# A change to a kernel

A Trainium2 kernel in raw Bass. Each change is traced through the code before it is run; then its result is given, and at the end why.

## The inputs

From the reference program:

~~~python
kernel_name = 'mk_conv_attn_hybrid_d2_conv_nhwc768_r4_8cf580'
~~~

The reference program's inputs, by name, type and shape:

~~~text
x: float32 [4, 16, 16, 192]
L0_conv_in_proj_w: float32 [192, 192]
L0_conv_conv_w: float32 [96, 1, 3, 3]
L0_conv_conv_b: float32 [96]
L0_conv_x_proj_w: float32 [4, 44, 96]
L0_conv_dt_projs_w: float32 [4, 96, 12]
L0_conv_dt_projs_b: float32 [4, 96]
L0_conv_A_logs: float32 [384, 16]
L0_conv_Ds: float32 [384]
L0_conv_out_norm_g: float32 [96]
L0_conv_out_norm_b: float32 [96]
L0_conv_out_proj_w: float32 [192, 96]
L1_attn_w_qkv: float32 [576, 192]
L1_attn_b_qkv: float32 [576]
L1_attn_w_proj: float32 [192, 192]
L1_attn_b_proj: float32 [192]
L1_attn_projection: float32 [64, 16]
L1_ffn_Wq: float32 [192, 192]
L1_ffn_bq: float32 [192]
L1_ffn_Wk: float32 [192, 192]
L1_ffn_bk: float32 [192]
L1_ffn_Wv: float32 [192, 192]
L1_ffn_bv: float32 [192]
L1_ffn_Wr: float32 [192, 12]
L1_ffn_br: float32 [12]
L1_ffn_Wo: float32 [192, 192]
L1_ffn_bo: float32 [192]
L1_ffn_ln_g: float32 [192]
L1_ffn_ln_b: float32 [192]
~~~

## The kernel

This version passes the check below. Parts that the changes do not touch are left out, as marked.

~~~python
from contextlib import ExitStack
import concourse.bass as bass
from concourse import mybir
F32 = mybir.dt.float32
BF16 = mybir.dt.bfloat16
ALU = mybir.AluOpType
ACT = mybir.ActivationFunctionType
AX_X = mybir.AxisListType.X
P = 128
IMAGES, SIDE, CH = 4, 16, 192
L = SIDE * SIDE
HALVES = 2
IMG = IMAGES // HALVES
TOK = IMG * L
TILES = TOK // P
CK = CH // 2
DI, NS, RANK, DIRS = 96, 16, 12, 4
GRP = P // NS
UNITS = DI // GRP
CHUNK = 32
CHUNKS = DI // CHUNK
PER_CHUNK = CHUNK // GRP
XROWS = RANK + 2 * NS
GN_SIZE = CH // 32
HEADS, HD, FEAT, TOPK = 12, 16, 64, 6
HPC = CK // HD
PAIRS = HEADS // 2
KERNEL_EPS = 0.001
PER_ROUND = TOPK // 2
# ... lines 30 to 42 stand in the diff
ONES = 13
BEHIND = (0, 0, 0, 6)
FIRST_STEP = 4
ADD_Y = 3
Z_GATED = 2
ACC_ROWS = IMG * (SIDE + 2) - 2
SCANS = HALVES * DIRS
SLOT_COUNT = SCANS * UNITS
# ... lines 51 to 66 left out
def side_work():
    beside = [[] for _ in range(SLOT_COUNT)]
    for at, step in FRONT_BESIDE:
        beside[at].append((step, 1))
    for i, step in enumerate(WEIGHT_STEPS):
        beside[WEIGHTS_FIRST + 2 * i].append((step, 0))
    steps = ATTN_STEPS + FFN_STEPS
    done, ready = [0, 0], [DIRS * UNITS + FIRST_STEP, DIRS * UNITS + FIRST_STEP + 1]
    for u in range(DIRS * UNITS, SLOT_COUNT):
# ... lines 76 to 88 left out
    at = {step: i for i, step in enumerate(steps)}
    done += [0, 0]
    rest = []
    while min(done) < len(steps):
        for n in range(IMAGES):
# ... lines 94 to 97 left out
            rest.append((steps[done[n]], n))
            done[n] += 1
    return beside, rest
def products(step, n):
    if step in NO_PRODUCT:
        return []
    if step in WEIGHT_STEPS:
# ... lines 105 to 107 left out
    if step in HEAD_STEPS:
# ... lines 109 to 111 left out
def preparing(u, at):
    n = (u - at) // UNITS + 1
    if u == max(0, at + SECOND_LATER - (at > PRE_INP)):
        return 1
    return n if (u - at) % UNITS == 0 and 1 < n < SCANS else None
def ring_plan():
    beside, rest = side_work()
    names = ["w_in", "gm0", "w_xp", "w_dt", "gv0", "w_alog", "xh0_0", "xh1_0", "w_fold", "gm1", "z_0", "gv1", "d0"]
    for u in range(SLOT_COUNT):
        if preparing(u, PRE_RAW):
            names.append(f"d{preparing(u, PRE_RAW)}")
# ... lines 123 to 125 left out
    for item in rest:
        names += products(*item)
    plan, held, turn = {}, [0] * FINAL_RING, 0
    for i, name in enumerate(names):
# ... lines 130 to 137 left out
def hybrid_kernel(nc, x, in_proj_w, conv_w, conv_b, x_proj_w, dt_w, dt_b, A_logs, Ds, norm_g, norm_b, out_proj_w,
# ... lines 139 to 142 left out
    with ExitStack() as ctx:
        ctx.enter_context(nc.allow_non_contiguous_dma(reason="small parameter vectors"))
        def sb(name, shape, dt=F32):
            return ctx.enter_context(nc.sbuf_tensor(name, shape, dt))
        def shared(name, *tenants):
            def words(shape, dt):
                n = 1
                for d in shape[1:]:
                    n *= d
                return n * (2 if dt == BF16 else 4) // 4
            room = sb(name, [P, max(sum(words(*t) for t in tenant) for tenant in tenants)])
            views = []
            for tenant in tenants:
                at = 0
                for shape, dt in tenant:
                    ap = room[0:shape[0], at:at + words(shape, dt)]
                    at += words(shape, dt)
                    if dt == BF16:
                        ap = ap.bitcast(BF16)
                    dims = "abcde"[:len(shape) - 1]
                    if len(dims) > 1:
                        ap = ap.rearrange(f"p ({' '.join(dims)}) -> p {' '.join(dims)}",
                                          **{d: shape[1 + i] for i, d in enumerate(dims)})
                    views.append(ap)
# ... lines 167 to 177 stand in the diff
        cw = sb("cw", [DI, 9])
        cb = sb("cb", [DI, 2])
        dtb = sb("dtb", [DI, DIRS])
        dsk = sb("dsk", [DI, DIRS])
        gb = sb("gb", [P, 3, CH])
# ... lines 183 to 187 left out
        band = sb("band", [P, 2 * DI - GRP])
        spread = sb("spread", [DI, PER_CHUNK, P], BF16)
# ... lines 190 to 193 left out
        a_log = sb("a_log", [P, DIRS * UNITS])
        a_neg = sb("a_neg", [P, DIRS * UNITS])
# ... lines 196 to 201 left out
        qkvw, pjw, fw, kp = shared("room_a", [([CK, 6, CH + 1], F32), ([CK, 2, CH + 1], F32), ([CK, 3, 2, CH], F32)],
                                   [([P, TILES, HEADS * FEAT], F32)])
        xnT, irep, prep, pmask, qp = shared(
            "room_b", [([CK, 2, HALVES * TOK], F32), ([FEAT, HPC, FEAT], F32), ([FEAT, HPC, HD], F32), ([CK, HPC, FEAT], F32)],
            [([P, PAIRS, TOK], F32)])
        valr = sb("valr", [1, IMG, 3 * HEADS, HD])
        acc, opw, hn = shared("room_e", [([DI, ACC_ROWS, SIDE], F32), ([CK, 2, DI], F32)], [([P, TILES, CH], F32)])
        inT, dtT, yn, gt, eq = shared("room_f", [([CK, 2, CH], F32), ([RANK, DIRS, DI], F32)],
                                      [([P, TILES, DI], F32), ([1, HEADS, HEADS], F32), ([1, HEADS, HEADS], F32)])
        inw, xpw, dtw, alog, ze, tn = shared("room_h", [([DI, 2, CH], F32), ([XROWS, DIRS, DI], F32), ([DI, DIRS, RANK], F32),
# ... lines 212 to 218 stand in the diff
        fq = [sb("fq0", [CK, 2, L])]
        fk = [sb(f"fk{i}", [CK, L]) for i in range(IMG)]
        fv = [sb(f"fv{i}", [P, 2, TOPK, 2 * HD]) for i in range(IMG)]
        wsv = [sb(f"wsv{i}", [CK + 1, 2, CK]) for i in range(IMG)]
        wos = [sb(f"wos{i}", [CK + 1, CH]) for i in range(IMG)]
        xpad, wsel1 = shared("room_w", [([DI, IMG, SIDE + 2, SIDE + 2], F32)], [([CK + 1, 2, 3, CK], F32)])
        wsel = [sb("wsel0", [CK + 1, 2, 3, CK]), wsel1]
        pbd, cT0 = shared("room_j", [([CK, HPC * FEAT], F32)], [([CK + 1, L], F32)])
        cT = [cT0, sb("cT1", [CK + 1, L])]
        b_rep = sb("b_rep", [P, 2, TOK])
        c_rep = sb("c_rep", [P, 2, TOK])
        pre_w = sb("pre_w", [DI, DIRS, DI + 2 * NS])
        bc = sb("bc", [P, TOK])
        spl = sb("spl", [DI, TOK])
# ... lines 233 to 241 stand in the diff
        xs = xs_room[0:DI]
        later = xs_room[:, 0, 1:DIRS, :].rearrange("p k t -> p (k t)")
        fq.append(xs_room[0:CK, 0, 0, :].rearrange("p (c l) -> p c l", c=2))
        n = TILES * CH
        ao = later[:, 0:n].rearrange("p (t c) -> p t c", t=TILES)
# ... lines 247 to 258 left out
        decay = sb("decay", [P, SLOTS, IMG, L])
        state = sb("state", [P, STATE_SLOTS, TOK])
        outp = sb("outp", [P, SLOTS, TOK])
        y_sum = sb("y_sum", [DI, TOK])
# ... lines 263 to 265 left out
        tT = sb("tT", [CK + 1, 2, TOK])
# ... lines 267 to 273 left out
        rank = sb("rank", [1, IMG, HEADS])
        val = sb("val", [1, IMG, 3, HEADS])
        msum = sb("msum", [1, IMG, HEADS])
        col = sb("col", [CK, 3, 2, IMG])
        hot = sb("hot", [CK, 2, 2, IMG, TOPK])
# ... lines 279 to 295 stand in the diff
        free = [sem(f"s_free{i}") for i in range(FINAL_RING)]
        beside, rest = side_work()
        def fetched(eng, name):
            eng.wait_ge(S["filled"], ring[name][0] + 1)
        def reuse(eng, name):
# ... lines 301 to 303 left out
        def taken(eng, name):
            eng.wait_ge(freed(name), ring[name][2] + 1)
# ... lines 306 to 313 left out
        block = ctx.enter_context(nc.Block())
        @block.sync
        def _(sp):
            for h in range(HALVES):
                sp.dma_start(x_tok[:, h * TILES:(h + 1) * TILES, :], x_d[:, h * TILES:(h + 1) * TILES, :]).then_inc(S["x"][h], 16)
            sp.dma_start(inw[:], in_proj_w.rearrange("(o p) c -> p o c", p=DI)).then_inc(S["w_in"], 16)
            sp.dma_start(xpw[:], x_proj_w.rearrange("k r c -> r k c")).then_inc(S["w_xp"], 16)
            sp.dma_start(dtw[:], dt_w.rearrange("k c r -> c k r")).then_inc(S["w_xp"], 16)
            sp.dma_start(alog[:], A_logs.rearrange("(g c) n -> g (c n)", c=GRP)).then_inc(S["w_alog"], 16)
            sp.dma_start(cw[:], conv_w.rearrange("c a y x -> c (a y x)")).then_inc(S["w_small"], 16)
            sp.dma_start(cb[:, 0:1], conv_b.rearrange("(c a) -> c a", a=1)).then_inc(S["w_small"], 16)
            sp.dma_start(dtb[:], dt_b.rearrange("k c -> c k")).then_inc(S["w_small"], 16)
            sp.dma_start(dsk[:], Ds.rearrange("(k c) -> c k", c=DI)).then_inc(S["w_small"], 16)
            sp.dma_start(opw[:], out_proj_w.rearrange("(o p) c -> p o c", p=CK)).then_inc(S["w_op"], 16)
            for i, v in enumerate((norm_g, norm_b)):
                sp.dma_start(gb[:, 0, i * DI:(i + 1) * DI], v.rearrange("(a c) -> a c", a=1).to_broadcast([P, DI])).then_inc(S["w_gb"], 16)
            for i, v in enumerate((ln_g, ln_b)):
                sp.dma_start(gb[:, 1 + i, :], v.rearrange("(a c) -> a c", a=1).to_broadcast([P, CH])).then_inc(S["w_gb"], 16)
            sp.dma_start(qkvw[:, :, 0:CH], w_qkv.rearrange("(o p) c -> p o c", p=CK)).then_inc(S["w_qkv"], 16)
            sp.dma_start(qkvw[:, :, CH], b_qkv.rearrange("(o p) -> p o", p=CK)).then_inc(S["w_qkv"], 16)
            sp.dma_start(proj[:], projection).then_inc(S["w_qkv"], 16)
            sp.dma_start(pjw[:, :, 0:CH], w_proj.rearrange("(o p) c -> p o c", p=CK)).then_inc(S["w_proj"], 16)
            sp.dma_start(pjw[:, :, CH], b_proj.rearrange("(o p) -> p o", p=CK)).then_inc(S["w_proj"], 16)
            for i, (w, b) in enumerate(((Wq, bq), (Wk, bk), (Wv, bv))):
                sp.dma_start(fw[:, i, :, :], w.rearrange("(o p) c -> p o c", p=CK)).then_inc(S["w_ffn"], 16)
                sp.dma_start(fT[:, i, :, CH], b.rearrange("(o p) -> p o", p=CK)).then_inc(S["w_ffn"], 16)
            sp.dma_start(wr[0:CK, :, :], Wr.rearrange("(o p) c -> p o c", p=CK)).then_inc(S["w_wo"], 16)
            sp.dma_start(wr[CK:CK + 1, 1, :], br.rearrange("(a c) -> a c", a=1)).then_inc(S["w_wo"], 16)
# ... lines 342 to 366 stand in the diff
                sp.dma_start(out_d[:, 2 * n:2 * n + 2, :], res[:, 2 * b:2 * b + 2, :]).then_inc(S["outd"][b], 16)
            for b in range(IMG):
                sp.wait_ge(S["outd"][b], 16 * HALVES)
        @block.gpsimd
        def _(pool):
# ... lines 372 to 376 left out
            g.memset(spread[:], 0.0).then_inc(S["zeroed"], 1)
# ... lines 378 to 384 left out
            at = NS * (DI - GRP)
# ... lines 386 to 389 left out
            g.affine_select(out=band[:], in_=band[:], pattern=[[-NS, 2 * DI - GRP]], compare_op=ALU.is_ge,
# ... lines 391 to 396 left out
            g.affine_select(out=band[:], in_=band[:], pattern=[[NS, 2 * DI - GRP]], compare_op=ALU.is_ge,
                            fill=0.0, base=NS - 1 - at, channel_multiplier=-1).then_inc(S["const"], 1)
            g.memset(neg_half[:], -0.5).then_inc(S["const"], 1)
            g.memset(xpad[:], 0.0).then_inc(S["const"], 1)
            def inv_sqrt(dst, src, ready, count, done):
                pool.wait_ge(S[ready], count)
                g.tensor_tensor(dst, src, neg_half[0:dst.shape[0], 0:dst.shape[1]], ALU.pow).then_inc(S[done], 1)
            pool.wait_ge(S["const"], 8)
            sel_s = spread[:].rearrange("p q (c n) -> p q c n", n=NS)
            for part in range(3):
                g.affine_select(out=sel_s, in_=sel_s, pattern=[[-GRP, PER_CHUNK], [-1, GRP], [0, NS]],
                                compare_op=ALU.not_equal, fill=1.0, base=-CHUNK * part,
                                channel_multiplier=1).then_inc(S["const2"], 1)
                pool.wait_ge(S["const2"], part + 1)
# ... lines 411 to 420 left out
            def orders(h):
                if h:
                    taken(pool, f"conv_{h}")
# ... lines 424 to 426 left out
                rows = xs[:, h, 0, :].rearrange("p (b l) -> p b l", b=IMG)
# ... lines 428 to 430 left out
                g.tensor_copy(xs[:, h, 2, :].rearrange("p (b l) -> p b l", b=IMG), rows[:, :, ::-1]).then_inc(S["xs"], 1)
                for b in range(IMG):
                    g.tensor_copy(xs[:, h, 3, b * L:(b + 1) * L].rearrange("p (x y) -> p x y", x=SIDE),
                                  grid[:, b, ::-1, ::-1]).then_inc(S["xs"], 1)
            def series(n):
                pool.wait_ge(S["sp_exp"], n + 1)
                pool.wait_ge(S["sp_max"], n)
# ... lines 438 to 454 stand in the diff
                g.tensor_tensor(outp[:, u % SLOTS, :], state[:, u % STATE_SLOTS, :], c_rep[:, n % 2, :],
                                ALU.mult).then_inc(S["outp"], 1)
            def side(step, n):
                h, b = n // IMG, n % IMG
# ... lines 459 to 461 left out
                for at, (tag, where) in enumerate((("y", "yT"), ("t", "o"), ("u", "p"), ("r", "fo"))):
# ... lines 463 to 469 left out
                    g.tensor_tensor(res[:, ts, :], res[:, ts, :], x_tok[:, 2 * n:2 * n + 2, :], ALU.add).then_inc(S["fin"], 1)
            orders(0)
            for u in range(SLOT_COUNT):
                if u > 0:
# ... lines 474 to 484 stand in the diff
            for item in beside[SLOT_COUNT - LAG]:
                side(*item)
            for item in rest:
                side(*item)
        @block.scalar
        def _(act):
            a = nc.scalar
            def evac(name, *copies):
                fetched(act, name)
                for dst, src in copies:
                    ins = a.copy(dst, src)
# ... lines 496 to 498 left out
            src = bank("w_xp")[0:DI, 0:DIRS * XROWS].rearrange("p (k r) -> p k r", k=DIRS)
            evac("w_xp", (pre_w[:, :, DI:], src[:, :, RANK:]))
            evac("w_dt", (dtT[:].rearrange("p a b -> p (a b)"), bank("w_dt")[0:RANK, 0:DIRS * DI]))
            def group_normed(h, b):
                for c in range(2):
                    s = 4 * h + 2 * c + b
                    a.activation(xnT[:, c, h * TOK + b * L:h * TOK + (b + 1) * L],
                                 gn_banks[2 * h + c][0:CK, b * L:(b + 1) * L],
                                 ACT.Identity, bias=gbi[:, s:s + 1], scale=grs[:, s:s + 1]).then_inc(S["xn"], 1)
            def front(step, h):
# ... lines 509 to 513 left out
                if step == "z":
                    src = bank(f"z_{h}")[:, 0:TILES * DI].rearrange("p (t c) -> p t c", t=TILES)
                    fetched(act, f"z_{h}")
                    a.copy(z[:, h, :, :], src).then_inc(S["z_kept"], 1)
                    if h:
                        act.wait_ge(S["gate_s"], h)
                    a.activation(ze[:], src, ACT.Exp, scale=-1.0).then_inc(freed(f"z_{h}"), 1)
                    taken(act, f"z_{h}")
# ... lines 522 to 543 left out
            taken(act, "w_alog")
            a.activation(a_neg[:], a_log[:], ACT.Exp).then_inc(S["a_exp"], 1)
# ... lines 546 to 558 left out
            def weights(step):
                if step == "w_out":
                    evac("w_out", (outT[:], bank("w_out")[0:DI, 0:CH]))
                elif step[:4] == "w_qk":
                    i, rc, c = (int(d) for d in step[4:])
                    rows, n = CK + c, HPC * FEAT
                    dst = qw[0:rows, c, rc * n:(rc + 1) * n] if i == 0 else kvw[0:rows, c, rc, 0:n]
                    evac(step, (dst, bank(step)[0:rows, 0:n]))
                elif step in ("w_v", "w_proj"):
                    srcs = bank(step)[:, 0:2 * CH].rearrange("p (c o k) -> p c o k", c=2, o=2)
                    dsts = [kvw[0:CK + c, c, :, HPC * FEAT:] if step == "w_v" else
                            pjT[0:CK + c, c, :].rearrange("p (o k) -> p o k", o=2) for c in range(2)]
                    evac(step, *[(dsts[c], srcs[0:CK + c, c, :, :]) for c in range(2)])
                elif step[:3] == "w_f":
                    evac(step, (fT[:, int(step[3]), :, 0:CH], bank(step)[0:CK, 0:2 * CH].rearrange("p (o k) -> p o k", o=2)))
# ... lines 574 to 585 stand in the diff
                if n > 0:
                    act.wait_ge(S["sp_s"], n)
# ... lines 588 to 609 stand in the diff
                if j % 2:
                    fetched(act, f"pv{n}")
                elif n >= IMG:
                    act.wait_ge(S["weighed"][p], n // IMG)
                name = f"pt{n}{j}"
# ... lines 615 to 626 left out
            def side(step, n):
# ... lines 628 to 646 left out
                elif step[:2] == "kv":
# ... lines 648 to 650 left out
                    a.copy(v1[:, t, j * HPC:(j + 1) * HPC, 0:HD],
                           bank(name)[:, HPC * FEAT:HPC * FEAT + CK].rearrange("p (h d) -> p h d", d=HD)).then_inc(freed(name), 1)
                elif step == "cx":
                    fetched(act, name)
                    src = bank(name)[:, 0:PAIRS * 2 * (HD + 1)].rearrange("p (i d) -> p i d", i=PAIRS)
                    a.copy(cbd[0:FEAT, b, :, 0:HD + 1], src[0:FEAT, :, 0:HD + 1]).then_inc(S["ctx_lo"], 1)
                    a.copy(cbd[FEAT:P, b, :, HD + 1:], src[FEAT:P, :, HD + 1:]).then_inc(freed(name), 1)
                elif step == "wqk":
# ... lines 659 to 661 left out
                    src = bank(name)[:, 0:4 * CK].rearrange("p (i c k) -> p i c k", i=2, c=2)
                    heads = lambda ap, e: ap.rearrange("p (j e d) -> p j e d", e=2, d=HD)[:, :, e, :]
                    fetched(act, name)
                    for c in range(2):
                        for e in range(2):
                            a.activation(heads(wsel[p][0:CK + c, c, e, :], e), heads(src[0:CK + c, 0, c, :], e), ACT.Copy, scale=HD ** -0.5)
                    evac(name, *[(wsel[p][0:CK + c, c, 2, :], src[0:CK + c, 1, c, :]) for c in range(2)])
                elif step == "wv":
                    src = bank(name)
                    if n == 0:
                        act.wait_ge(S["w_bo"], 16 * IMG)
                    evac(name, (wsv[p][0:CK, 0, :], src[0:CK, 0:CK]), (wsv[p][0:CK + 1, 1, :], src[0:CK + 1, CK:2 * CK]),
                         (wos[p][0:CK, :], src[0:CK, CH:2 * CH]))
# ... lines 675 to 680 left out
                elif step == "fv":
                    act.wait_ge(S["ones"], ONES)
                    src = bank(name)[:, 0:2 * CK].rearrange("p (t i e d) -> p t i e d", t=2, e=2, d=HD)
                    dst = fv[p][:].rearrange("p t (i e) c -> p t i e c", e=2)
                    evac(name, *[(dst[:, t, :, e, e * HD:(e + 1) * HD], src[:, t, :, e, :]) for t in range(2) for e in range(2)])
# ... lines 686 to 688 left out
                elif step in ("t0", "t1"):
                    for j in range(int(step[1]), TOPK, 2):
                        turned_probs(n, j)
            pre_raw(0)
            pre_softplus(0)
# ... lines 694 to 703 stand in the diff
            for u in range(SLOT_COUNT):
                expo(u)
                if preparing(u, PRE_RAW + LAG):
# ... lines 707 to 717 stand in the diff
                side(*item)
            for item in rest:
                side(*item)
        @block.vector
        def _(dve):
            v = nc.vector
            v.memset(decay[:], 0.0).then_inc(S["ones"], 1)
# ... lines 725 to 727 left out
            def group_stats(h):
                for c in range(2):
                    dve.wait_ge(S["gn_turned"], 2 * h + c + 1)
                    for b in range(IMG):
                        v.bn_stats(gst[:, 4 * h + 2 * c + b, :], gn_banks[2 * h + c][0:CK, b * L:(b + 1) * L]).then_inc(S["gn_stats"], 1)
# ... lines 733 to 735 left out
            def group_deviations(h):
# ... lines 737 to 740 left out
                taken(dve, f"gm{h}")
                v.tensor_tensor(gdv[:, four], gmv[:, four, 0], gmean[:, four], ALU.subtract).then_inc(S["gn_dev"], 1)
# ... lines 743 to 746 left out
            def group_rsqrt(h):
# ... lines 748 to 750 left out
                taken(dve, f"gv{h}")
# ... lines 752 to 762 left out
            v.tensor_scalar(a_log[:], bank("w_alog")[:, 0:DIRS * UNITS], LOG_MAX, None, ALU.min).then_inc(freed("w_alog"), 1)
# ... lines 764 to 783 left out
            def weights(step):
                if step == "w_out":
                    dve.wait_ge(S["w_qkv"], 48)
                    dve.wait_ge(S["ident"], 1)
                    v.tensor_copy(prep[:], proj[:].unsqueeze(1).to_broadcast([FEAT, HPC, HD])).then_inc(S["repl"], 1)
                    v.tensor_copy(irep[:], ident[0:FEAT, 0:FEAT].unsqueeze(1).to_broadcast([FEAT, HPC, FEAT])).then_inc(S["repl"], 1)
# ... lines 790 to 795 left out
            for b in range(IMG):
                taken(dve, f"xh{b}_0")
# ... lines 798 to 812 left out
            dve.wait_ge(S["a_exp"], 1)
# ... lines 814 to 819 left out
            def pre_clip(n):
                dve.wait_ge(S["raw"], n + 1)
                v.tensor_scalar(spl[:], step2[:, 0, :], SOFTPLUS_LINEAR, None, ALU.min).then_inc(S["sp_in"], 1)
            def pre_ln(n):
                dve.wait_ge(S["sp_ln"], n + 1)
                v.scalar_tensor_tensor(spl[:], spe[:], SERIES_BELOW, spl[:], ALU.is_ge, ALU.mult).then_inc(S["sp_l"], 1)
            def pre_max(n):
                dve.wait_ge(S["sp_l"], 2 * n + 1)
                v.tensor_tensor(step2[:, 0, :], step2[:, 0, :], spl[:], ALU.max).then_inc(S["sp_l"], 1)
            def pre_max_series(n):
                dve.wait_ge(S["sp_l"], 2 * n + 2)
                dve.wait_ge(S["sp_s"], n + 1)
                v.tensor_tensor(step2[:, 0, :], step2[:, 0, :], sps[:], ALU.max).then_inc(S["sp_max"], 1)
            def pre_inp(n):
                h, k = n // DIRS, n % DIRS
# ... lines 835 to 848 stand in the diff
            def scan(u):
                dve.wait_ge(S["drive"], u + 1)
                dve.wait_ge(S["decay"], u + 1)
                if u >= STATE_SLOTS:
                    dve.wait_ge(S["outp"], u - STATE_SLOTS + 1)
                v.tensor_tensor_scan(state[:, u % STATE_SLOTS, :], decay[:, u % SLOTS, :, :].rearrange("p b l -> p (b l)"),
                                     inp_bc[u % 2][:, :], 0.0, ALU.mult, ALU.add).then_inc(S["state"], 1)
            def add_y(n):
                h, k = n // DIRS, n % DIRS
                dve.wait_ge(S["y_mm"], UNITS * (n + 1))
                rows = y_sum[:].rearrange("p (b l) -> p b l", b=IMG)
                turned = y_sum[:].rearrange("p (b y x) -> p b x y", b=IMG, x=SIDE)
                if n > 0:
                    dve.wait_ge(S["y_ev"], n)
                if k == 0:
# ... lines 864 to 866 left out
                    v.scalar_tensor_tensor(y_sum[:], xs[:, h, 0, :], dsum[:, 0:1], y_acc[0:DI, :],
                                           ALU.mult, ALU.add).then_inc(S["y_ev"], 1)
                elif k == 2:
                    v.tensor_tensor(rows, rows, y_acc[0:DI, :].rearrange("p (b l) -> p b l", b=IMG)[:, :, ::-1],
                                    ALU.add).then_inc(S["y_ev"], 1)
                else:
                    for b in range(IMG):
                        src = y_acc[0:DI, b * L:(b + 1) * L].rearrange("p (x y) -> p x y", x=SIDE)
                        if k == 3:
                            src = src[:, ::-1, ::-1]
                        v.tensor_tensor(turned[:, b, :, :], turned[:, b, :, :], src, ALU.add).then_inc(S["y_ev" if b else "y_part"], 1)
# ... lines 878 to 886 left out
            def normed(n, i, dst, src_of, tag):
                b = n % IMG
                dve.wait_ge(S["rsqrt_" + tag], n + 1)
                for t in range(2):
                    v.tensor_scalar(dst[:, 2 * b + t, :], src_of(t), mv[:, i, 2 * b + t, 0:1], rs[:, i, 2 * b + t:2 * b + t + 1],
                                    ALU.subtract, ALU.mult).then_inc(S["norm_" + tag], 1)
            def normed_affine(n, i, dst, src_of, tag, gain, bias, product=None):
# ... lines 894 to 897 left out
                for t in range(2):
                    v.scalar_tensor_tensor(dst[:, 2 * b + t, :], src_of(t), mv[:, i, 2 * b + t, 0:1], gain, ALU.subtract,
                                           ALU.mult).then_inc(freed(product) if product and t == 1 else S["norm_" + tag], 1)
                dve.wait_ge(S["norm_" + tag], each * n + each - 2)
                if product:
                    taken(dve, product)
                for t in range(2):
                    v.scalar_tensor_tensor(dst[:, 2 * b + t, :], dst[:, 2 * b + t, :], rs[:, i, 2 * b + t:2 * b + t + 1], bias,
                                           ALU.mult, ALU.add).then_inc(S["norm_" + tag], 1)
            def residual(dst, src, name):
                fetched(dve, name)
                v.tensor_tensor(dst, src, bank(name)[:, 0:2 * CH].rearrange("p (t c) -> p t c", t=2), ALU.add).then_inc(freed(name), 1)
                taken(dve, name)
            def route(n):
# ... lines 912 to 916 left out
                taken(dve, name)
                li = lg_.unsqueeze(2).to_broadcast([1, HEADS, HEADS])
                lj = lg_.unsqueeze(1).to_broadcast([1, HEADS, HEADS])
# ... lines 920 to 930 left out
                v.tensor_tensor(gt[:], tri[:], val_[:, 2, :].unsqueeze(1).to_broadcast([1, HEADS, HEADS]), ALU.mult).then_inc(S["slot_of"], 1)
# ... lines 932 to 934 left out
                v.tensor_tensor(val_[:, 1, :], msum_, lg_, ALU.subtract).then_inc(S["vals"], 1)
                dve.wait_ge(S["vals"], 2 * (n + 1))
                v.tensor_copy(valr[:, b, :, :], val_.rearrange("p a b -> p (a b)").unsqueeze(2).to_broadcast([1, 3 * HEADS, HD])).then_inc(S["val_rows"], 1)
            def row_max(n, j):
# ... lines 939 to 943 left out
                if before:
                    taken(dve, "s%d%d" % before)
                v.tensor_reduce(nmax[p][:, i, :], bank(name)[:, :].rearrange("p (q k) -> p q k", q=2), AX_X, ALU.max,
                                negate=True).then_inc(S["prob_max"][p], 1)
            def keep_heads(n):
# ... lines 949 to 951 left out
                taken(dve, f"pd{n}")
                v.tensor_tensor(cT[p][0:CK, :], bank(f"pv{n}")[0:CK, 0:L], inv_den[p], ALU.mult).then_inc(freed(f"pv{n}"), 1)
            def side(step, n):
# ... lines 955 to 966 left out
                elif step == "yn":
                    src = f"yT_{n}"
                    normed_affine(n, 0, yn, lambda t: bank(src)[:, t * DI:(t + 1) * DI], "y", gb[:, 0, 0:DI], gb[:, 0, DI:], src)
# ... lines 970 to 984 left out
                elif step == "at":
                    fetched(dve, name)
                    src = bank(name)[:, 0:2 * HEADS * (HD + 1)].rearrange("p (t h d) -> p t h d", t=2, h=HEADS)
                    v.reciprocal(arec[:, ts, :].unsqueeze(3), src[:, :, :, HD:HD + 1]).then_inc(S["a_rec"], 1)
                    dve.wait_ge(S["a_rec"], n + 1)
                    for t in range(2):
                        v.tensor_tensor(ao[:, 2 * b + t, :].rearrange("p (h d) -> p h d", d=HD), src[:, t, :, 0:HD],
                                        arec[:, 2 * b + t, :].unsqueeze(2).to_broadcast([P, HEADS, HD]),
# ... lines 993 to 1000 left out
                elif step == "cr":
# ... lines 1002 to 1005 left out
                    taken(dve, f"cr_{n}")
# ... lines 1007 to 1015 left out
                    for i in range(2):
                        v.tensor_tensor(sel_m[:, b, i, :, :], dmatch[:].unsqueeze(1).to_broadcast([CK, TOPK, HD]),
                                        hot[:, 0, i, b, :].unsqueeze(2).to_broadcast([CK, TOPK, HD]), ALU.mult).then_inc(S["sel"], 1)
                        v.tensor_tensor(sel_u[:, b, i, :, :], dmatch[:].unsqueeze(1).to_broadcast([CK, TOPK, HD]),
                                        hot[:, 1, i, b, :].unsqueeze(2).to_broadcast([CK, TOPK, HD]), ALU.mult).then_inc(S["sel"], 1)
# ... lines 1021 to 1033 left out
            dve.wait_ge(S["sp_exp"], 1)
            v.tensor_scalar(sps[:], spe[:], -0.5, 1.0, ALU.mult, ALU.add).then_inc(S["sp_t"], 1)
            dve.wait_ge(S["sp_t"], 1)
            v.tensor_tensor(sps[:], sps[:], spe[:], ALU.mult).then_inc(S["sp_s"], 1)
            pre_ln(0)
# ... lines 1039 to 1049 stand in the diff
                if u % UNITS == ADD_Y and u > UNITS:
                    add_y(u // UNITS - 1)
                drive_of(u)
                scan(u)
                for at, part in ((PRE_CLIP, pre_clip), (PRE_LN, pre_ln), (PRE_MAX, pre_max), (PRE_MAX_SERIES, pre_max_series), (PRE_INP, pre_inp)):
                    if preparing(u, at):
                        part(preparing(u, at))
                for item in beside[u - LAG] if u >= LAG else []:
                    side(*item)
            add_y(SCANS - 1)
            for item in beside[SLOT_COUNT - LAG]:
                side(*item)
            for item in rest:
                side(*item)
        @block.tensor
        def _(pe):
# ... lines 1066 to 1073 left out
            def turn_input(h):
                pe.wait_ge(S["x"][h], 16)
                for c in range(2):
                    for t in range(TILES):
                        ins = t_.transpose(gn_banks[2 * h + c][0:CK, t * P:(t + 1) * P],
# ... lines 1079 to 1109 left out
            done(t_.transpose(b_[:, 0:DIRS * UNITS], alog[:], ident[0:DIRS * UNITS, 0:DIRS * UNITS]))
            turn_input(1)
            taken(pe, "w_in")
# ... lines 1113 to 1119 left out
            taken(pe, "w_dt")
# ... lines 1121 to 1124 left out
            def front(step, h):
                b_ = begin(f"{step}_{h}")
                pe.wait_ge(S["xn"], 4 * (h + 1))
                if step == "xh":
                    for c in range(2):
                        ins = t_.matmul(b_[0:DI, :], inT[:, c, 0:DI], xnT[:, c, h * TOK:(h + 1) * TOK], start=(c == 0), stop=(c == 1))
                else:
                    for t in range(TILES):
                        for c in range(2):
                            at = h * TOK + t * P
# ... lines 1135 to 1137 left out
            def weights(name):
# ... lines 1139 to 1147 left out
                elif name[:4] == "w_qk":
                    i, rc, c = (int(d) for d in name[4:])
                    taken(pe, "w_pbd")
# ... lines 1151 to 1167 left out
            def pre(n):
                h, k = n // DIRS, n % DIRS
                if k == 0:
                    taken(pe, f"conv_{h}")
                else:
                    pe.wait_ge(S["xs"], 5 * (h + 1))
                b_ = begin(f"d{n}")
                done(t_.matmul(b_[:, :], pre_w[:, k, :], xs[:, h, k, :], start=True, stop=True))
            def spread_out(u):
                n, g12 = u // UNITS, u % UNITS
                j, q = g12 // PER_CHUNK, g12 % PER_CHUNK
# ... lines 1179 to 1190 stand in the diff
                pe.wait_ge(S["outp"], u + 1)
                if g12 == 0 and n > 0:
                    pe.wait_ge(S["y_ev"], n)
                at = DI - GRP - GRP * g12
                t_.matmul(y_acc[0:DI, :], band[:, at:at + DI], outp[:, u % SLOTS, :],
                          start=(g12 == 0), stop=(g12 == UNITS - 1)).then_inc(S["y_mm"], 1)
            def scores(n, r):
# ... lines 1198 to 1200 left out
                for q in range(2):
                    for j, b_ in zip(heads, banks_):
                        rows = slice(2 * HD * (j // 2), 2 * HD * (j // 2 + 1))
                        ins = t_.matmul(b_[:, q * L:(q + 1) * L], fq[p][rows, r, q * P:(q + 1) * P], fk[p][rows, :],
# ... lines 1205 to 1207 left out
            def turn_probs(n, r):
                p = n % IMG
                for j in range(r, TOPK, 2):
                    b_ = begin(f"pt{n}{j}")
                    taken(pe, f"s{n}{j}")
# ... lines 1213 to 1217 left out
            def weigh_values(n, r):
# ... lines 1219 to 1223 left out
                for j in heads:
                    taken(pe, f"pt{n}{j}")
                for kt in range(2):
                    for dst in ("pv", "pd"):
                        for j in heads:
                            at = 2 * HD * (j // 2)
                            held = fv[p][:, kt, j, :] if dst == "pv" else one_of[:, r, :, :].rearrange("p e d -> p (e d)")
                            ins = t_.matmul(bank(f"{dst}{n}")[at:at + 2 * HD, 0:L], held, probT[p][:, j // 2, kt, :],
# ... lines 1232 to 1236 left out
            def turn(b_, src, b):
                for c in range(2):
                    for t in range(2):
                        ins = t_.transpose(b_[0:CK, c * L + t * P:c * L + (t + 1) * P], src[:, 2 * b + t, c * CK:(c + 1) * CK], idn)
                done(ins)
            def side(step, n):
                h, b = n // IMG, n % IMG
                p = b
                if step[:4] == "conv":
                    third = int(step[4])
                    b_ = begin(f"conv_{n}") if third == 0 else bank(f"conv_{n}")
                    if third == 0:
                        taken(pe, f"xh_{n}")
# ... lines 1250 to 1269 left out
                if step == "yT":
                    pe.wait_ge(S["y_ev"], DIRS * (h + 1))
# ... lines 1272 to 1279 left out
                elif step == "o":
                    taken(pe, f"gT_{n}")
# ... lines 1282 to 1287 left out
                elif step[0] == "q":
                    taken(pe, f"tT_{n}")
# ... lines 1290 to 1300 left out
                elif step == "cx":
                    for tj in ("00", "01", "10", "11"):
                        taken(pe, f"kv{tj}_{n}")
# ... lines 1304 to 1310 left out
                elif step == "at":
                    taken(pe, f"cx_{n}")
# ... lines 1313 to 1339 left out
                elif step == "cr":
                    pe.wait_ge(S["val_rows"], n + 1)
                    for u in range(3):
                        for i in range(2):
                            rows = valr[:, b, u * HEADS + i * HPC:u * HEADS + (i + 1) * HPC, :].rearrange("p a b -> p (a b)")
# ... lines 1345 to 1411 left out
            pe.wait_ge(S["y_ev"], SCANS)
# ... lines 1413 to 1437 left out
~~~

## The check

Each version is built for the chip and then run in the instruction-level simulator with its race detector on. The run must end, and the outputs must be finite and agree with the reference within bounds. A version can fail by a data race, a semaphore race, a deadlock, NaN or inf, wrong values, a read of memory that it has not written, or a refusal by the build. The simulator fills memory that was never written with NaN and refuses most reads of bytes that still belong to an earlier tile.

## Change 1, to the kernel above

~~~diff
--- before.py
+++ after.py
@@ -30,13 +30,15 @@
 RING = 3
 SLOTS = 3
 STATE_SLOTS = 4
+STEP_SLOTS = 3
+AT_ROWS, AT_REPEAT, AT_STEP, AT_STACK = 0, 3, 2, 7
 Y_LAG = 3
 SOFTPLUS_LINEAR = 40.0
 SERIES_BELOW = 0.0025
 LAG = 1
 PRE_RAW, PRE_CLIP, PRE_EXP, PRE_SERIES, PRE_LN = -4, -3, -2, -1, -1
 PRE_MAX, PRE_MAX_SERIES, PRE_INP = 0, 1, 2
-PRE_HI, PRE_REST, PRE_MID, PRE_LO = (2, 3), (4, 5), (5, 6), (6, 6)
+PRE_HI, PRE_REST, PRE_MID, PRE_LO = 3, 4, 5, 6
 SECOND_LATER = 3
 LOG_MAX = 82.0
 CONST2 = 3 + 1 + HPC + TOPK
@@ -167,11 +169,13 @@
             return views
         def sem(name):
             return ctx.enter_context(nc.semaphore(name))
-        step_bc = [ctx.enter_context(nc.psum_tensor(f"step_bc{i}", [P, TOK], F32)) for i in range(2)]
+        step_rows = nc.dram_tensor("step_rows", [2, DI, TOK], F32, kind="Internal").ap()
+        bc_rows = nc.dram_tensor("bc_rows", [2, 2, NS, TOK], F32, kind="Internal").ap()
+        spare = [ctx.enter_context(nc.psum_tensor(f"spare{i}", [P, TOK], F32)) for i in range(2)]
         inp_bc = [ctx.enter_context(nc.psum_tensor(f"inp_bc{i}", [P, TOK], F32)) for i in range(2)]
         y_acc = ctx.enter_context(nc.psum_tensor("y_acc", [P, TOK], F32))
         banks = [ctx.enter_context(nc.psum_tensor(f"ring{i}", [P, TOK], F32)) for i in range(RING)]
-        banks += step_bc + inp_bc + [y_acc]
+        banks += spare + inp_bc + [y_acc]
         def bank(name):
             return banks[ring[name][1]]
         x_tok = sb("x_tok", [P, HALVES * TILES, CH])
@@ -212,7 +216,7 @@
                                                         ([DIRS * UNITS, P], F32)], [([P, TILES, DI], F32)],
                                              [([P, TILES, CH], F32)])
         sg, gT = shared("room_i", [([DI, TOK], F32)], [([DI, TOK], F32)])
-        stack, prob1, probT1 = shared("room_s", [([DI, 2, CHUNKS, 2 * TOK], BF16)],
+        stack, step_rep, prob1, probT1 = shared("room_s", [([DI, 2, CHUNKS, TOK], BF16), ([P, STEP_SLOTS, TOK], F32)],
                                       [([P, PER_ROUND, 2, L], F32), ([P, PER_ROUND, 2, L], F32)])
         prob = [sb("prob0", [P, PER_ROUND, 2, L]), prob1]
         probT = [sb("probT0", [P, PER_ROUND, 2, L]), probT1]
@@ -233,9 +237,9 @@
         spe = sb("spe", [DI, TOK])
         sps = sb("sps", [DI, TOK])
         step2 = sb("step2", [DI, 2, TOK])
-        hi = sb("hi", [DI, 2, TOK], BF16)
-        mid = sb("mid", [DI, 2, TOK], BF16)
-        lo = sb("lo", [DI, 2, TOK], BF16)
+        hi = sb("hi", [DI, TOK], BF16)
+        mid = sb("mid", [DI, TOK], BF16)
+        lo = sb("lo", [DI, TOK], BF16)
         sel_m = sb("sel_m", [CK, IMG, 2, TOPK, HD])
         sel_u = sb("sel_u", [CK, IMG, 2, TOPK, HD])
         (xs_room,) = shared("room_g", [([P, HALVES, DIRS, TOK], F32)])
@@ -279,17 +283,18 @@
         nmax = [sb(f"nmax{i}", [P, PER_ROUND, 2]) for i in range(2)]
         inv_den = [spl[0:CK, i * L:(i + 1) * L] for i in range(2)]
         one_of = sb("one_of", [P, 2, 2, HD])
-        gn_banks = [step_bc[0], step_bc[1], inp_bc[0], inp_bc[1]]
+        gn_banks = [spare[0], spare[1], inp_bc[0], inp_bc[1]]
         S = {n: sem("s_" + n) for n in (
             "w_in w_op w_xp w_alog w_small w_gb w_qkv w_proj w_ffn w_wo w_bo zeroed const const2 ones ident filled repl small neg_a "
             "gn_turned gn_stats gn_dev gn_var gn_eps gn_rsqrt gn_bias xn padded z_kept gate_e gate_s conv conv_e taps minus_cb xs0 xs "
-            "a_exp raw b_there c_there sp_t sp_s sp_l sp_max sp_in sp_exp sp_ln step hi rest mid lo bc_step bc_inp decay drive state outp y_mm y_ev y_part "
+            "a_exp raw b_there c_there sp_t sp_s sp_l sp_max sp_in sp_exp sp_ln step hi rest mid lo bc_kept step_kept bc_inp decay drive state outp y_mm y_ev y_part "
             "stat_y agg_y eps_y rsqrt_y norm_y gate stat_t agg_t eps_t rsqrt_t norm_t ctx_lo a_rec att "
             "stat_u agg_u eps_u rsqrt_u norm_u router_in logit_eq rank slot_of vals val_rows hot sel "
             "stat_r agg_r eps_r rsqrt_r norm_r wsel_zero fin"
         ).split()}
         S["outd"] = [sem(f"s_outd{b}") for b in range(IMG)]
         S["stack"] = [sem(f"s_stack{j}") for j in range(CHUNKS)]
+        S["step_rep"] = [sem(f"s_step_rep{j}") for j in range(STEP_SLOTS)]
         S["x"] = [sem(f"s_x{h}") for h in range(HALVES)]
         for n in ("key", "prob_max", "prob", "weighed"):
             S[n] = [sem(f"s_{n}{i}") for i in range(2)]
@@ -342,25 +347,57 @@
             sp.dma_start(wo[:], Wo.rearrange("(o p) c -> p o c", p=CK)).then_inc(S["w_wo"], 16)
             for i in range(IMG):
                 sp.dma_start(wos[i][CK:CK + 1, :], bo.rearrange("(a c) -> a c", a=1)).then_inc(S["w_bo"], 16)
-            def repeat(n, at, dst, gone, there):
+            def keep_rows(n):
+                taken(sp, f"d{n}")
+                sp.dma_start(bc_rows[n % 2].rearrange("i s t -> (i s) t"), bc[DI:, :]).then_inc(S["bc_kept"], 16)
+            def repeat_rows(n, i, dst, gone, there):
+                sp.wait_ge(S["bc_kept"], 16 * (n + 1))
                 if n >= 2:
                     sp.wait_ge(S[gone], UNITS * (n - 1))
-                for c in range(GRP):
-                    sp.dma_start(dst[c * NS:(c + 1) * NS, n % 2, :], bc[at:at + NS, :]).then_inc(S[there], 16)
-            for n in range(SCANS):
-                taken(sp, f"d{n}")
-                repeat(n, DI, b_rep, "drive", "b_there")
-                if n > 0:
-                    repeat(n, DI + NS, c_rep, "outp", "c_there")
+                sp.dma_start(dst[:, n % 2, :], bc_rows[n % 2, i].unsqueeze(0).to_broadcast([GRP, NS, TOK])).then_inc(S[there], 16)
+            def keep_step(n):
+                sp.wait_ge(S["sp_max"], n + 1)
+                if n >= 2:
+                    sp.wait_ge(S["decay"], UNITS * (n - 1))
+                sp.dma_start(step_rows[n % 2], step2[:, 0, :]).then_inc(S["step_kept"], 16)
+            def repeat_step(u):
+                n, g12 = u // UNITS, u % UNITS
+                if g12 == 0:
+                    sp.wait_ge(S["step_kept"], 16 * (n + 1))
+                if u >= STEP_SLOTS:
+                    sp.wait_ge(S["decay"], u - STEP_SLOTS + 1)
+                rows = step_rows[n % 2, GRP * g12:GRP * (g12 + 1), :]
+                sp.dma_start(step_rep[:, u % STEP_SLOTS, :], rows.unsqueeze(1).to_broadcast([GRP, NS, TOK])
+                             ).then_inc(S["step_rep"][u % STEP_SLOTS], 16)
+            def stack_chunk(n, j):
                 if n >= 2:
                     sp.wait_ge(S["bc_inp"], UNITS * (n - 1))
-                for j in range(CHUNKS):
-                    for part, (src, s) in enumerate(((hi, "hi"), (mid, "mid"), (lo, "lo"))):
-                        sp.wait_ge(S[s], 2 * (n + 1))
-                        sp.dma_start(stack[CHUNK * part:CHUNK * (part + 1), n % 2, j, :],
-                                     src[CHUNK * j:CHUNK * (j + 1), :, :]).then_inc(S["stack"][j], 16)
-                    if n == 0 and j == 0:
-                        repeat(n, DI + NS, c_rep, "outp", "c_there")
+                for part, (src, s) in enumerate(((hi, "hi"), (mid, "mid"), (lo, "lo"))):
+                    sp.wait_ge(S[s], n + 1)
+                    sp.dma_start(stack[CHUNK * part:CHUNK * (part + 1), n % 2, j, :],
+                                 src[CHUNK * j:CHUNK * (j + 1), :]).then_inc(S["stack"][j], 16)
+            keep_rows(0)
+            repeat_rows(0, 0, b_rep, "drive", "b_there")
+            repeat_rows(0, 1, c_rep, "outp", "c_there")
+            keep_step(0)
+            for u in range(STEP_SLOTS):
+                repeat_step(u)
+            for j in range(CHUNKS):
+                stack_chunk(0, j)
+            for u in range(SLOT_COUNT):
+                n = u // UNITS + 1
+                if n < SCANS:
+                    if u % UNITS == AT_ROWS + (SECOND_LATER if n == 1 else 0):
+                        keep_rows(n)
+                    if u % UNITS == AT_STEP + (SECOND_LATER if n == 1 else 0):
+                        keep_step(n)
+                    if u % UNITS == AT_REPEAT + (SECOND_LATER if n == 1 else 0):
+                        repeat_rows(n, 0, b_rep, "drive", "b_there")
+                        repeat_rows(n, 1, c_rep, "outp", "c_there")
+                if u + STEP_SLOTS < SLOT_COUNT:
+                    repeat_step(u + STEP_SLOTS)
+                if n < SCANS and 0 <= u % UNITS - AT_STACK < CHUNKS:
+                    stack_chunk(n, u % UNITS - AT_STACK)
             for n in range(IMAGES):
                 h, b = n // IMG, n % IMG
                 sp.wait_ge(S["fin"], n + 1)
@@ -438,17 +475,16 @@
                 g.tensor_scalar(sps[:], spe[:], -0.5, 1.0, ALU.mult, ALU.add).then_inc(S["sp_t"], 1)
                 pool.wait_ge(S["sp_t"], n + 1)
                 g.tensor_tensor(sps[:], sps[:], spe[:], ALU.mult).then_inc(S["sp_s"], 1)
-            def left_of_hi(n, i):
-                pool.wait_ge(S["step"], n + 1)
-                pool.wait_ge(S["hi"], 2 * n + i + 1)
-                g.tensor_tensor(step2[:, i, :], step2[:, i, :], hi[:, i, :], ALU.subtract).then_inc(S["rest"], 1)
-            def left_of_mid(n, i):
-                pool.wait_ge(S["mid"], 2 * n + i + 1)
-                g.tensor_tensor(lo[:, i, :], step2[:, i, :], mid[:, i, :], ALU.subtract).then_inc(S["lo"], 1)
+            def left_of_hi(n):
+                pool.wait_ge(S["hi"], n + 1)
+                g.tensor_tensor(step2[:, 1, :], step2[:, 1, :], hi[:], ALU.subtract).then_inc(S["rest"], 1)
+            def left_of_mid(n):
+                pool.wait_ge(S["mid"], n + 1)
+                g.tensor_tensor(lo[:], step2[:, 1, :], mid[:], ALU.subtract).then_inc(S["lo"], 1)
             def weigh(u):
                 n, g12 = u // UNITS, u % UNITS
                 if g12 == 0:
-                    pool.wait_ge(S["c_there"], 16 * GRP * (n + 1))
+                    pool.wait_ge(S["c_there"], 16 * (n + 1))
                 pool.wait_ge(S["state"], u + 1)
                 if u >= SLOTS:
                     pool.wait_ge(S["y_mm"], u - SLOTS + 1)
@@ -474,11 +510,10 @@
                     weigh(u - 1)
                 if preparing(u, PRE_SERIES):
                     series(preparing(u, PRE_SERIES))
-                for i in range(2):
-                    if preparing(u, PRE_REST[i]):
-                        left_of_hi(preparing(u, PRE_REST[i]), i)
-                    if preparing(u, PRE_LO[i]):
-                        left_of_mid(preparing(u, PRE_LO[i]), i)
+                if preparing(u, PRE_REST):
+                    left_of_hi(preparing(u, PRE_REST))
+                if preparing(u, PRE_LO):
+                    left_of_mid(preparing(u, PRE_LO))
                 for item in beside[u - LAG] if u >= LAG else []:
                     side(*item)
             weigh(SLOT_COUNT - 1)
@@ -574,12 +609,12 @@
             def pre_raw(n):
                 fetched(act, f"d{n}")
                 if n > 0:
-                    act.wait_ge(S["lo"], 2 * n)
+                    act.wait_ge(S["step_kept"], 16 * n)
+                    act.wait_ge(S["step"], n)
                 a.activation(step2[:, 0, :], bank(f"d{n}")[0:DI, :], ACT.Identity,
                              bias=dtb[:, n % DIRS:n % DIRS + 1]).then_inc(S["raw"], 1)
                 if n > 0:
-                    act.wait_ge(S["b_there"], 16 * GRP * n)
-                    act.wait_ge(S["c_there"], 16 * GRP * n)
+                    act.wait_ge(S["bc_kept"], 16 * n)
                 a.copy(bc[DI:, :], bank(f"d{n}")[DI:, :]).then_inc(freed(f"d{n}"), 1)
             def pre_softplus(n):
                 act.wait_ge(S["sp_in"], n + 1)
@@ -588,22 +623,22 @@
                 a.activation(spe[:], spl[:], ACT.Exp).then_inc(S["sp_exp"], 1)
                 act.wait_ge(S["sp_exp"], n + 1)
                 a.activation(spl[:], spe[:], ACT.Ln, bias=1.0).then_inc(S["sp_ln"], 1)
-            def pre_hi(n, i):
-                act.wait_ge(S["step"] if i else S["sp_max"], n + 1)
+            def pre_hi(n):
+                act.wait_ge(S["step"], n + 1)
                 if n > 0:
                     for j in range(CHUNKS):
                         act.wait_ge(S["stack"][j], 16 * 3 * n)
-                a.copy(hi[:, i, :], step2[:, i, :]).then_inc(S["hi"], 1)
-            def pre_mid(n, i):
-                act.wait_ge(S["rest"], 2 * n + i + 1)
-                a.copy(mid[:, i, :], step2[:, i, :]).then_inc(S["mid"], 1)
+                a.copy(hi[:], step2[:, 1, :]).then_inc(S["hi"], 1)
+            def pre_mid(n):
+                act.wait_ge(S["rest"], n + 1)
+                a.copy(mid[:], step2[:, 1, :]).then_inc(S["mid"], 1)
             def expo(u):
-                act.wait_ge(S["bc_step"], u + 1)
+                act.wait_ge(S["step_rep"][u % STEP_SLOTS], 16 * (u // STEP_SLOTS + 1))
                 if u >= SLOTS:
                     act.wait_ge(S["state"], u - SLOTS + 1)
                 at = u % (DIRS * UNITS)
                 a.activation(decay[:, u % SLOTS, :, 1:L],
-                             step_bc[u % 2][:, :].rearrange("p (b l) -> p b l", b=IMG)[:, :, 1:L],
+                             step_rep[:, u % STEP_SLOTS, :].rearrange("p (b l) -> p b l", b=IMG)[:, :, 1:L],
                              ACT.Exp, scale=a_neg[:, at:at + 1]).then_inc(S["decay"], 1)
             def turned_probs(n, j):
                 p, i = n % IMG, j // 2
@@ -694,10 +729,8 @@
             act.wait_ge(S["gn_bias"], 2)
             for b in range(IMG):
                 group_normed(1, b)
-            for i in range(2):
-                pre_hi(0, i)
-            for i in range(2):
-                pre_mid(0, i)
+            pre_hi(0)
+            pre_mid(0)
             front("z", 0)
             act.wait_ge(S["neg_a"], 1)
             act.wait_ge(S["ones"], ONES)
@@ -707,11 +740,10 @@
                     pre_raw(preparing(u, PRE_RAW + LAG))
                 if preparing(u, PRE_EXP):
                     pre_softplus(preparing(u, PRE_EXP))
-                for i in range(2):
-                    if preparing(u, PRE_HI[i]):
-                        pre_hi(preparing(u, PRE_HI[i]), i)
-                    if preparing(u, PRE_MID[i]):
-                        pre_mid(preparing(u, PRE_MID[i]), i)
+                if preparing(u, PRE_HI):
+                    pre_hi(preparing(u, PRE_HI))
+                if preparing(u, PRE_MID):
+                    pre_mid(preparing(u, PRE_MID))
                 for item in beside[u - LAG] if u >= LAG else []:
                     side(*item)
             for item in beside[SLOT_COUNT - LAG]:
@@ -835,14 +867,13 @@
                 dve.wait_ge(S["sp_max"], n + 1)
                 if k > 0:
                     dve.wait_ge(S["xs"], 5 * (h + 1))
+                if n > 0:
+                    dve.wait_ge(S["lo"], n)
                 v.tensor_tensor(step2[:, 1, :], step2[:, 0, :], xs[:, h, k, :], ALU.mult).then_inc(S["step"], 1)
-            def left_of_hi(n, i):
-                dve.wait_ge(S["hi"], 2 * n + i + 1)
-                v.tensor_tensor(step2[:, i, :], step2[:, i, :], hi[:, i, :], ALU.subtract).then_inc(S["rest"], 1)
             def drive_of(u):
                 n = u // UNITS
                 if u % UNITS == 0:
-                    dve.wait_ge(S["b_there"], 16 * GRP * (n + 1))
+                    dve.wait_ge(S["b_there"], 16 * (n + 1))
                 dve.wait_ge(S["bc_inp"], u + 1)
                 v.tensor_tensor(inp_bc[u % 2][:, :], b_rep[:, n % 2, :], inp_bc[u % 2][:, :],
                                 ALU.mult).then_inc(S["drive"], 1)
@@ -1039,11 +1070,10 @@
             pre_max(0)
             pre_max_series(0)
             pre_inp(0)
-            left_of_hi(0, 0)
-            left_of_hi(0, 1)
-            for i in range(2):
-                dve.wait_ge(S["mid"], i + 1)
-                v.tensor_tensor(lo[:, i, :], step2[:, i, :], mid[:, i, :], ALU.subtract).then_inc(S["lo"], 1)
+            dve.wait_ge(S["hi"], 1)
+            v.tensor_tensor(step2[:, 1, :], step2[:, 1, :], hi[:], ALU.subtract).then_inc(S["rest"], 1)
+            dve.wait_ge(S["mid"], 1)
+            v.tensor_tensor(lo[:], step2[:, 1, :], mid[:], ALU.subtract).then_inc(S["lo"], 1)
             for u in range(SLOT_COUNT):
                 if u == Z_GATED:
                     front("z", 0)
@@ -1179,12 +1209,8 @@
                 if q == 0:
                     pe.wait_ge(S["stack"][j], 16 * 3 * (n + 1))
                 if u >= 2:
-                    pe.wait_ge(S["decay"], u - 1)
-                t_.matmul(step_bc[u % 2][:, :], spread[:, q, :], stack[:, n % 2, j, 0:TOK], start=True, stop=True
-                          ).then_inc(S["bc_step"], 1)
-                if u >= 2:
                     pe.wait_ge(S["state"], u - 1)
-                t_.matmul(inp_bc[u % 2][:, :], spread[:, q, :], stack[:, n % 2, j, TOK:2 * TOK], start=True, stop=True
+                t_.matmul(inp_bc[u % 2][:, :], spread[:, q, :], stack[:, n % 2, j, :], start=True, stop=True
                           ).then_inc(S["bc_inp"], 1)
             def sum_states(u):
                 n, g12 = u // UNITS, u % UNITS
~~~

### Trace

1. The hunks, in order.
 - Constants: `STEP_SLOTS = 3`, the `AT_*` positions, and `PRE_HI` to `PRE_LO` become scalars.
 - DRAM `step_rows` [2,96,512] and `bc_rows` [2,2,16,512] appear; `step_bc` banks become `spare`.
 - `room_s` holds a halved `stack` plus `step_rep` [128,3,512]; `hi`, `mid`, `lo` lose a dimension.
 - Semaphores: `bc_step` goes; `bc_kept`, `step_kept` and `step_rep[0..2]` come.
 - SP: repeats go through DRAM, interleaved by slot.
 - Pool, ACT and DVE split only the `step2[:, 1, :]` product.
 - ACT: `pre_raw` waits change, and `expo` reads `step_rep`.
 - DVE: `pre_inp` waits on `lo`; `drive_of` waits `16 * (n + 1)`.
 - PE: the step matmul goes.

2. Space and views of `room_s`. New `stack` has 2·3·512 bf16 = 6144 bytes, and `step_rep` 3·512·4 = 6144, total 12288. The other tenant is twice 3·2·256·4 = 12288, the old size. Four views are returned to four names. Now `probT1` lies exactly on `step_rep`. ACT writes `probT1`; in the tail, after the loop, its own `expo` calls have already waited for and read every `step_rep` fill. The placement of image 1's steps in `side_work` is left out.

3. Shapes and operands. `step_rep` takes [8,16,512] from DRAM into 128 rows, row c·16+s, the order used by `a_neg` and `spread`. `bc_rows[n % 2, i]` broadcast over 8 copies gives the same order. The retained stack DMA previously paired [32,2,512] with [32,1024], so differing dimensions of equal count were accepted there. ACT reads fp32 SBUF: legal.

4. Who writes the DRAM bytes first? `keep_step(0)` precedes `repeat_step(0)`, which waits `step_kept` 16; at u=12n, `g12 == 0` waits 16(n+1). `repeat_rows` waits `bc_kept` 16(n+1). Both reads follow complete writes.

5. Is a DRAM half overwritten during a read? `keep_step(n)` waits `decay` 12(n-1), hence every `expo` of n-2 and its fill. `keep_rows(n)` has no direct wait. At slot 12(n-1), SP has already waited `decay` 12(n-1) through `repeat_step`; this implies `state` ≥ 12(n-1)-3, thus a `drive_of` of scan n-2 that saw its `b_there`, and `outp` ≥ 12(n-1)-7, thus a `weigh` of n-2 that saw `c_there`. For n=2 the figures are `state` 9 and `outp` 5. No overlap.

6. Slot reuse. `repeat_step(3)` waits `decay` 1, `repeat_step(50)` waits 48, and `repeat_step(95)` waits 93: each means the previous reader finished. `expo(3)` waits semaphore 0 at 32, `expo(95)` semaphore 2 at 512. One semaphore per slot, never two transfers in flight on one.

7. `step2`, `bc` and the split. `pre_raw(n)` waits `step_kept` 16n and `step` n, the last readers of row 0. The copy into `bc` waits `bc_kept` 16n. `pre_inp(n)` waits `lo` n before replacing row 1. `hi` waits all stack DMAs; `mid` follows on ACT and `lo` waits `mid`. The stack semaphores have ACT observing 48n before the next transfers are released.

8. Can SP block itself? For n=1, `preparing` puts `PRE_MAX_SERIES` at u=4, `PRE_INP` and `PRE_HI` at 5, `PRE_LO` at 8. `keep_step(1)` sits at u=5 and needs DVE past `scan(4)`; step fills up to 7 are already issued. `stack_chunk(1,0)` at u=7 needs `lo` from Pool slot 8, which needs `state` 8; fills up to 10 are issued. For n=4, `keep_step` at 38 needs DVE slot 37, with fills through 40 issued. The last stack chunks at 81 wait on `lo` from slot 78. No cycle.

9. PE. The `state` u-1 wait guards `inp_bc[u % 2]`; the removed `decay` wait guarded only `step_bc`. `stack_chunk(n)` waits `bc_inp` 12(n-1), so PE has read that half. Clean.

10. `b_there` is now one 16 per scan, and the old ACT wait on it has gone. Can scan n+1's transfer be in flight before DVE passes `wait_ge(S["b_there"], 16 * (n + 1))`? SP runs `keep_step(n+1)` at slot 12n+2, before the repeat at 12n+3. It waits `sp_max` n+2, incremented by `pre_max_series(n+1)` at DVE slot 12n+1, behind `drive_of(12n)` in its queue. DVE has passed the wait, so this semaphore is ordered.

11. The same question for `c_there`. Its consumer is Pool, in `weigh(12n)`: `pool.wait_ge(S["c_there"], 16 * (n + 1))`. Removed with the ACT block is `act.wait_ge(S["c_there"], 16 * GRP * n)`, which formerly held the next set back until this one landed. For repeat 1 at u=6, `keep_step(1)` implies `scan(4)`, which waits `outp` 1, so `weigh(0)` saw `c_there` 16. Closed for that trip only.

12. Next trip, n=1: repeat 2 is issued at u=15. `repeat_rows(2, 1, ...)` waits `outp` 12, so only `weigh(11)` is finished. `weigh(12)` is the one that waits `c_there` 32. `keep_step(2)` implies `scan(13)`, which waits `outp` 10. The last `repeat_step(17)` waits `decay` 15; `expo(14)` waits `state` 12; `scan(11)` waits `outp` 8. `series(2)` sits at Pool slot 11, before `weigh(12)` in slot 13. None of the printed chains reaches a wait for `c_there` 32.

13. Repeat 2 may therefore add to `c_there` while repeat 1 still owes increments and Pool awaits 32. The Trainium skill's DMA page says transfers of one issuing engine do not complete FIFO, and that two in flight on one semaphore can let the earlier threshold pass with the earlier data missing; it asks for one semaphore per in-flight slot. SP queue order therefore does not close this. The same holds at n=4 (slot 51: `outp` 48 waited, `weigh(48)` unproved) and n=6 (slot 75).

14. Weighing: space, DRAM reuse, step slots and deadlock close. `c_there` remains, where increments of two transfers can satisfy one wait. In time the earlier transfer has about twelve slots to land, so wrong values are unlikely. A detector that follows waits should report the semaphore first; one that treats SP transfers as ordered would let the version pass.

Verdict before the run: it fails with a semaphore race (chance of passing: 45 in 100).

### Result

The version failed with a semaphore race.

~~~text
SemaphoreRace: SP (I-180) increments semaphore 141:s_c_there from 32 to 48 and is not ordered after Pool (I-660)'s wait for it >= 32, which can be met by SP (I-132) (incremented it to 32) and also by this update: on hardware the wait may pass after either.
~~~

## Trying a fix

Steps 12 and 13 found it: I-180 is repeat 2's C transfer (`s_c_there` 32 to 48), I-132 repeat 1's (to 32), and Pool's I-660 is the wait in `weigh(12)`. The repair must order each transfer after its predecessor's completion.

~~~diff
--- before.py
+++ after.py
@@ -353,4 +353,6 @@
             def repeat_rows(n, i, dst, gone, there):
                 sp.wait_ge(S["bc_kept"], 16 * (n + 1))
+                if n > 0:
+                    sp.wait_ge(S[there], 16 * n)
                 if n >= 2:
                     sp.wait_ge(S[gone], UNITS * (n - 1))
~~~

SP now sees `c_there` 32 before it issues the transfer that raises it to 48, so that update follows the increments that Pool's wait counts. Every later scan, and `b_there`, gets the same order. The awaited transfer was issued a scan earlier and needs nothing further from SP, so no cycle arises; space is unchanged. The remaining risk is a later fault that this message hid, such as the left-out guards of `probT1` over `step_rep`. Chance of passing: 86 in 100.

The patched version passed the check.

The run confirms that the reported race is gone and that no other fault stops the check; the patched version was not run on a chip. The patch cures the fault by holding each repeat until its predecessor on that semaphore has landed. It gives up any overlap of the two. The "must" in the try is too strict: an increment ordered after Pool's wait is also safe, so a wait by SP for `outp` to count `weigh(12 * (n - 1))` before repeat n would order it too. The same wait on `b_there` is more than the fault needs if step 10 holds, and no run tested it alone. The left-out `probT1` guards were only named as a risk.

## Why change 1 failed

The deciding rule is in the message and on the DMA page of the Trainium skill: two DMAs in flight on one semaphore can fill an earlier threshold before the earlier data has landed.

Before the change, `act.wait_ge(S["c_there"], 16 * GRP * n)` stood ahead of the copy that frees `d{n}`, and SP took `d{n}` before its repeats. Each set had thus landed before the next was issued.

The trace in hindsight. The forecast was right. Steps 12 and 13 decided it, with `outp` 12, 10 and 8 counted correctly.

Step 5's argument for "No overlap" does not hold for C rows in the failing version. It lets `keep_rows(3)` rest on `weigh(12)` having seen `c_there` 32, which scan 2's increments could help meet, so that wait does not prove the scan 1 read of that `bc_rows` half finished. The patched version closes this too: SP waits for 32 in repeat 2, before `keep_rows(3)`.

Step 14's "about twelve slots" is false for the reported pair: repeats 1 and 2 are issued at u = 6 and u = 15, nine apart.

Step 10's slots are false for the first trip: with `SECOND_LATER`, `keep_step(1)` is at slot 5, repeat 1 at 6 and `pre_max_series(1)` at DVE slot 4. DVE has still passed `drive_of(0)`, so its conclusion is the same.

Step 2 left the placement of image 1's steps to unprinted lines. The patched version's pass settles, for the simulator, that doubt and those on space and deadlock. It does not test step 10's argument for `b_there`, because the patch gives that semaphore a direct wait too; the argument rests on the printed chain through `keep_step`. The race message, not that pass, answers step 14's doubt whether SP transfers count as ordered: the increments of these two on `c_there` do not.

To carry over. When a change removes a wait that held back the next DMA on a shared semaphore, check for each trip that the remaining waits before the new transfer prove either that the previous transfer has landed or that the consumer's wait for it has passed. Here a count of finished uses stopped one short of the use that contains that wait.
